# A change to a kernel

A Trainium2 kernel in Tile for eight cores. Each change is traced through the code before it is run; then its result is given, and at the end why.

## The inputs

From the reference program:

~~~python
kernel_name = 'mk_sandwich_d2_jaxref_r8_bbb123'
~~~

The reference program's inputs, by name, type and shape, before any split over the cores:

~~~text
L0_attn_x: bfloat16 [8, 512, 128]
L0_attn_wq: bfloat16 [128, 128]
L0_attn_bq: bfloat16 [128]
L0_attn_wk: bfloat16 [128, 128]
L0_attn_bk: bfloat16 [128]
L0_attn_wv: bfloat16 [128, 128]
L0_attn_bv: bfloat16 [128]
L0_attn_wo: bfloat16 [128, 128]
L0_attn_bo: bfloat16 [128]
L0_ffn_W_fc: bfloat16 [512, 128]
L0_ffn_ln_w: bfloat16 [512]
L0_ffn_ln_b: bfloat16 [512]
L0_ffn_W_proj: bfloat16 [128, 512]
L1_attn_Wq: bfloat16 [16, 128, 64]
L1_attn_Wk: bfloat16 [16, 128, 64]
L1_attn_Wv: bfloat16 [16, 128, 64]
L1_attn_Wo: bfloat16 [1024, 128]
L1_attn_gamma: bfloat16 [128]
L1_attn_beta: bfloat16 [128]
L1_ffn_Wq: bfloat16 [128, 128]
L1_ffn_bq: bfloat16 [128]
L1_ffn_Wk: bfloat16 [128, 128]
L1_ffn_bk: bfloat16 [128]
L1_ffn_Wv: bfloat16 [128, 128]
L1_ffn_bv: bfloat16 [128]
L1_ffn_Wo: bfloat16 [128, 128]
L1_ffn_bo: bfloat16 [128]
L1_ffn_router_w: bfloat16 [128, 1]
L1_ffn_router_b: bfloat16 [1]
L1_ffn_W1: bfloat16 [4, 128, 512]
L1_ffn_b1: bfloat16 [4, 512]
L1_ffn_W2: bfloat16 [4, 512, 128]
L1_ffn_b2: bfloat16 [4, 128]
L1_ffn_ln1_g: bfloat16 [128]
L1_ffn_ln1_b: bfloat16 [128]
L1_ffn_ln2_g: bfloat16 [128]
L1_ffn_ln2_b: bfloat16 [128]
~~~

## The kernel

This version passes the check below.

~~~python
from concourse import mybir
import concourse.bass as bass
dt = mybir.dt
A = mybir.AluOpType
F = mybir.ActivationFunctionType
ET = mybir.EngineType
X = mybir.AxisListType.X
BF = dt.bfloat16
FP = dt.float32
NT = 4
SC8 = 8.0 ** -0.5
SC64 = 0.125
Z_HI = 1e30
Z_LO = 1e-30
LAT = {"A": 80, "V": 130, "P": 110, "E": 210}
WARM = 8000.0
TICK = 3413.0
DUTY = 0.5
TABLE = 1283
def input_shard_spec():
    return {"L0_attn_x": (("core_a", "core_b", "hbm"), None, None)}
def V(d, n=False):
    return ("op", "V", d, n, None)
def PL(d, n=False):
    return ("op", "P", d, n, None)
def PE(d, n=False, w=1.0):
    return ("op", "E", d, n, w)
def AC(d, n=False, tab=None):
    return ("op", "A", d, n, tab)
class Task:
    def __init__(self, gen, prio):
        self.gen, self.prio, self.t, self.all = gen, prio, 0.0, 0.0
        self.req = None
class Order:
    def __init__(self, banks, slots, limits, filler):
        self.filler = filler
        self.pe = []
        self.slots = [[0.0, t] for t in slots]
        self.halves = [[[0.0, b[:, 0:512]], [0.0, b[:, 512:1024]]] for b in banks]
        self.full = banks
        self.lim = limits
        self.used = {k: 0 for k in limits}
        self.held = {}
        self.free = {"A": 0.0, "V": 0.0, "P": 0.0, "E": 0.0}
        self.ev = {}
        self.tab = "E"
        self.tasks = []
        self.now = 0.0
        self.log = []
    def add(self, gen, prio):
        t = Task(gen, prio)
        self.tasks.append(t)
        self.resume(t, None)
    def resume(self, t, val):
        try:
            t.req = t.gen.send(val)
        except StopIteration:
            t.req = None
            self.tasks.remove(t)
    def take(self, kind, now):
        busy = {id(h) for hs in self.held.values() for h in hs}
        if kind == "S":
            for i in sorted(range(len(self.full)), key=lambda i: max(h[0] for h in self.halves[i])):
                hs = self.halves[i]
                if not any(id(h) in busy for h in hs):
                    b = self.full[i]
                    self.held[id(b)] = hs
                    return max(h[0] for h in hs), b
            return None
        fr = [(id(hs[1 - k]) not in busy, max(h[0], now), i, k) for i, hs in enumerate(self.halves)
              for k, h in enumerate(hs) if id(h) not in busy]
        if not fr:
            return None
        _, ft, i, k = min(fr)
        h = self.halves[i][k]
        self.held[id(h[1])] = [h]
        return ft, h[1]
    def settle(self, force):
        moved = True
        while moved:
            moved = False
            for t in sorted(self.tasks, key=lambda t: t.prio):
                r = t.req
                while r is not None and t in self.tasks:
                    k = r[0]
                    if k == "wait":
                        if not all(n in self.ev for n in r[1]):
                            break
                        t.t = max([t.t] + [self.ev[n] for n in r[1]])
                        self.resume(t, None)
                    elif k == "slot":
                        if not self.slots or (t.t > self.now + 1500 and not force):
                            break
                        self.slots.sort(key=lambda b: b[0])
                        ft, b = self.slots.pop(0)
                        t.t = max(t.t, ft)
                        self.resume(t, b)
                    elif k == "unslot":
                        self.slots.append([t.t, r[1]])
                        self.resume(t, None)
                    elif k == "set":
                        self.ev[r[1]] = t.t
                        self.resume(t, None)
                    elif k == "sync":
                        t.t = max(t.t, t.all)
                        self.resume(t, None)
                    elif k == "bank":
                        if self.used[r[1]] >= self.lim[r[1]] or (t.t > self.now + 200 and not force):
                            break
                        got = self.take(r[1], t.t)
                        if got is None:
                            break
                        self.used[r[1]] += 1
                        t.t = max(t.t, got[0])
                        self.resume(t, got[1])
                    elif k == "free":
                        self.used[r[1]] -= 1
                        for h in self.held.pop(id(r[2])):
                            h[0] = t.t
                        self.resume(t, None)
                    else:
                        break
                    moved = True
                    r = t.req
    def keep_warm(self, t0):
        if "zer" not in self.ev or t0 < self.ev["zer"] or self.free["E"] > t0 - 40:
            return False
        self.pe = [p for p in self.pe if p[0] > t0 - TICK]
        if sum(p[1] for p in self.pe) > (DUTY if t0 > WARM else 1.0) * TICK:
            return False
        busy = {id(h) for hs in self.held.values() for h in hs}
        fr = [h for hs in self.halves for h in hs if id(h) not in busy and h[0] < t0 - 300]
        if not fr:
            return False
        h = min(fr, key=lambda h: h[0])
        d = 215 if t0 > WARM else 427
        self.filler(h[1])
        self.free["E"] = t0 + d
        self.pe.append((t0, d))
        self.log.append((t0, d, "E", 99))
        return True
    def run(self):
        while self.tasks:
            self.settle(False)
            cands = {}
            for t in self.tasks:
                r = t.req
                if r[0] == "op":
                    cands.setdefault(r[1], []).append((t, r[2], r[4]))
                elif r[0] == "any":
                    e = min(r[1], key=lambda e: max(self.free[e], t.t) + r[1][e])
                    cands.setdefault(e, []).append((t, r[1][e], None))
            if not cands:
                self.settle(True)
                if not any(t.req[0] in ("op", "any") for t in self.tasks):
                    if self.tasks:
                        raise RuntimeError("stuck: " + str([(t.prio, t.req) for t in self.tasks]))
                continue
            best = None
            for e, cs in cands.items():
                t0 = max(self.free[e], min(c[0].t for c in cs))
                if best is None or t0 < best[0]:
                    best = (t0, e)
            t0, e = best
            if self.keep_warm(t0):
                continue
            c = min((c for c in cands[e] if c[0].t <= t0), key=lambda c: (c[0].prio, c[0].t))
            t, dur, tab = c
            start = t0
            if e == "E":
                dur *= 0.55 if start > WARM else 1.0
                self.pe.append((start, dur * tab))
            elif tab is not None and tab != self.tab:
                start += TABLE
                self.tab = tab
            fin = start + dur
            self.free[e] = fin
            self.log.append((start, dur, e, t.prio))
            self.now = t0
            nodep = t.req[0] == "op" and t.req[3]
            t.all = max(t.all, fin + LAT[e])
            t.t = max(t.t, start) if nodep else max(t.t, fin + LAT[e])
            self.resume(t, e)
class Net:
    def __init__(self, tc, ins, pools, banks):
        self.tc = tc
        self.nc = tc.nc
        self.ins = ins
        self.c, self.w, self.s, self.bp, self.pt = pools
        self.banks = banks
        self.k = 0
    def load(self):
        nc, c, ins = self.nc, self.c, self.ins
        W = self.W = {}
        xr = ins["L0_attn_x"].rearrange("b (t p) d -> p (b t) d", p=128)
        self.xin = [c.tile([128, 128], BF, name=f"xin{t}") for t in range(NT)]
        def ld(key, shape, src, eng=None):
            tl = c.tile(shape, BF, name="w_" + key)
            (eng or nc.sync).dma_start(out=tl[:], in_=src)
            W[key] = tl
        def col(key, name, eng=None):
            ld(key, [128, 1], ins[name].rearrange("(p o) -> p o", o=1), eng)
        def bc(key, name, n):
            src = ins[name]
            if len(src.shape) == 2:
                src = src.rearrange("a b -> (a b)")
            ld(key, [128, n], src.rearrange("(o n) -> o n", o=1).broadcast_to([128, n]))
        nc.sync.dma_start(out=self.xin[0][:], in_=xr[:, 0, :])
        nc.scalar.dma_start(out=self.xin[1][:], in_=xr[:, 1, :])
        ld("wk", [128, 128], ins["L0_attn_wk"][:, :])
        ld("wq", [128, 128], ins["L0_attn_wq"][:, :], nc.scalar)
        col("bk", "L0_attn_bk")
        col("bq", "L0_attn_bq", nc.scalar)
        nc.sync.dma_start(out=self.xin[2][:], in_=xr[:, 2, :])
        ld("wv", [128, 128], ins["L0_attn_wv"][:, :], nc.scalar)
        bc("bv", "L0_attn_bv", 128)
        nc.scalar.dma_start(out=self.xin[3][:], in_=xr[:, 3, :])
        ld("wfc", [128, 4, 128], ins["L0_ffn_W_fc"].rearrange("(c p) d -> p c d", p=128))
        ld("wo", [128, 128], ins["L0_attn_wo"][:, :])
        ld("wpj", [128, 4, 128], ins["L0_ffn_W_proj"].rearrange("o (c p) -> o c p", p=128))
        self.bz = c.tile([128, 2816], BF, name="bz")
        ro = 0
        self.brow, self.bsrc = {}, []
        for key, name, n in (("bo", "L0_attn_bo", 128), ("b2o", "L1_ffn_bo", 128), ("b2", "L1_ffn_b2", 512), ("b1", "L1_ffn_b1", 2048)):
            src = ins[name]
            if len(src.shape) == 2:
                src = src.rearrange("a b -> (a b)")
            self.bsrc.append((ro, n, src.rearrange("(o n) -> o n", o=1)))
            self.brow[key] = self.bz[:, ro:ro + n]
            ro += n
        self.ld, self.col, self.bc = ld, col, bc
    def load_late(self):
        nc, ins = self.nc, self.ins
        ld, col, bc = self.ld, self.col, self.bc
        ld("lnw", [128, 4], ins["L0_ffn_ln_w"].rearrange("(c p) -> p c", p=128))
        ld("lnb", [128, 4], ins["L0_ffn_ln_b"].rearrange("(c p) -> p c", p=128))
        for k in "qkv":
            ld("w1" + k, [128, 16, 64], ins["L1_attn_W" + k].rearrange("h d e -> d h e"))
        ld("w1o", [128, 8, 128], ins["L1_attn_Wo"].rearrange("(c p) d -> p c d", p=128))
        bc("gam", "L1_attn_gamma", 128)
        bc("bet", "L1_attn_beta", 128)
        for k in "qkvo":
            ld("w2" + k, [128, 128], ins["L1_ffn_W" + k][:, :])
        col("b2q", "L1_ffn_bq")
        col("b2k", "L1_ffn_bk")
        bc("b2v", "L1_ffn_bv", 128)
        bc("rw", "L1_ffn_router_w", 128)
        bc("rb", "L1_ffn_router_b", 1)
        for k in ("ln1_g", "ln1_b", "ln2_g", "ln2_b"):
            bc(k, "L1_ffn_" + k, 128)
        ld("W1", [128, 4, 512], ins["L1_ffn_W1"].rearrange("e d f -> d e f"))
        ld("W2", [128, 16, 128], ins["L1_ffn_W2"].rearrange("e (c p) d -> p (e c) d", p=128))
    def rows(self):
        for ro, n, src in self.bsrc:
            self.nc.sync.dma_start(out=self.bz[0:1, ro:ro + n], in_=src)
    def alloc_consts(self):
        c = self.c
        self.sts = [c.tile([128, 9], FP, name=f"st{i}") for i in range(20)]
        self.sti = [0, 0]
        self.nhalf = c.tile([128, 1], FP, name="nhalf")
        self.idf = c.tile([128, 128], FP, name="idf")
        self.idb = c.tile([128, 128], BF, name="idb")
        self.hm = c.tile([128, 4, 128], BF, name="hm")
        self.ones = c.tile([128, 128], BF, name="ones")
        self.onef = c.tile([128, 128], FP, name="onef")
        self.zer = c.tile([128, 512], BF, name="zer")
        self.e0 = c.tile([128, 128], BF, name="e0")
        self.io4 = c.tile([128, 4], FP, name="io4")
        self.rz = c.tile([128, 192], FP, name="rz")
        self.rbf = c.tile([128, 1], FP, name="rbf")
        self.warm = c.tile([128, 1], FP, name="warm")
        self.av = [c.tile([128, 16, 9], BF, name=f"ava{t}") for t in range(NT)]
        self.bv = [c.tile([128, 16, 65], BF, name=f"bva{t}") for t in range(NT)]
        self.cv = [c.tile([128, 16, 9], BF, name=f"cva{t}") for t in range(NT)]
    def consts_v(self):
        nc = self.nc
        yield V(60)
        nc.vector.memset(self.nhalf[:], -0.5)
        yield ("set", "nh")
        for i in range(4):
            yield from self.st_init(i)
        yield ("set", "st")
        yield V(200, True)
        nc.vector.memset(self.ones[:], 1.0)
        yield V(300, True)
        nc.vector.memset(self.zer[:], 0.0)
        yield ("set", "zer")
        for t in range(NT):
            yield V(60, True)
            nc.vector.memset(self.av[t][:, :, 8:9], 1.0)
        yield ("set", "av")
        yield ("wait", ["h1"])
        yield V(100)
        h4 = self.c.tile([128, 4], FP, name="h4")
        nc.vector.tensor_reduce(out=h4[:], in_=self.h1[:].rearrange("p (g m) -> p m g", m=4), axis=X, op=A.add)
        yield AC(520)
        nc.scalar.activation(out=self.hm[:], in_=h4[:].unsqueeze(2).broadcast_to([128, 4, 128]), func=F.Copy)
        yield ("set", "hm")
        for i in range(4, 20):
            yield from self.st_init(i)
        yield ("set", "st2")
    def st_init(self, i):
        nc, st = self.nc, self.sts[i]
        yield V(60, True)
        nc.vector.memset(st[:, 6:8], 0.0)
        yield V(60, True)
        nc.vector.memset(st[:, 8:9], 128 * (1e-3 if i >= 16 else 1e-5))
    def table(self):
        yield ("wait", ["nh"])
        yield AC(1500)
        self.nc.scalar.activation(out=self.warm[:], in_=self.nhalf[:], func=F.Exp)
    def consts_p(self):
        nc, c = self.nc, self.c
        yield PL(200)
        nc.gpsimd.memset(self.idf[:], 1.0)
        yield PL(200)
        nc.gpsimd.affine_select(out=self.idf[:], in_=self.idf[:], pattern=[[1, 128]], compare_op=A.is_equal,
                                fill=0.0, base=0, channel_multiplier=-1)
        yield PL(180)
        nc.gpsimd.tensor_copy(out=self.idb[:], in_=self.idf[:])
        yield ("set", "id")
        h1 = self.h1 = c.tile([128, 16], FP, name="h1")
        yield PL(60)
        nc.gpsimd.memset(h1[:], 1.0)
        yield PL(100)
        nc.gpsimd.affine_select(out=h1[:], in_=h1[:], pattern=[[-8, 16]], compare_op=A.is_ge,
                                fill=0.0, base=0, channel_multiplier=1)
        yield PL(100)
        nc.gpsimd.affine_select(out=h1[:], in_=h1[:], pattern=[[8, 16]], compare_op=A.is_ge,
                                fill=0.0, base=7, channel_multiplier=-1)
        yield ("set", "h1")
        yield PL(200)
        nc.gpsimd.memset(self.e0[:], 0.0)
        yield PL(100)
        nc.gpsimd.memset(self.e0[0:1, :], 1.0)
        for h in range(2):
            yield PL(750)
            nc.gpsimd.memset(self.bz[:, h * 1408:h * 1408 + 1408].bitcast(FP), 0.0)
        self.rows()
        self.load_late()
        yield ("set", "late")
        yield PL(200)
        nc.gpsimd.memset(self.onef[:], 1.0)
        for e in range(4):
            yield PL(60)
            nc.gpsimd.memset(self.io4[:, e:e + 1], float(e))
        for t in range(NT):
            yield PL(80)
            nc.gpsimd.memset(self.bv[t][:, :, 64:65], 1.0)
            yield PL(80)
            nc.gpsimd.memset(self.cv[t][:, :, 8:9], 1.0)
        yield ("wait", ["c0"])
        yield PL(124)
        nc.gpsimd.tensor_copy(out=self.rbf[:], in_=self.W["rb"][:])
    def ffn_weights(self):
        nc, c, W = self.nc, self.c, self.W
        self.q = {}
        yield ("wait", ["id", "fw", "late"])
        for key in ("wfc", "wpj"):
            if key == "wpj":
                yield ("wait", ["a3"])
            w = W[key]
            rs = c.tile([128, 1], FP, name="rs" + key)
            ab = self.bp.tile([128, 512], BF, name="ab")
            wf = w[:].rearrange("p a b -> p (a b)")
            yield AC(480)
            nc.scalar.activation(out=ab[:], in_=wf, func=F.Abs, accum_out=rs[:])
            ps = yield ("bank", "M")
            yield PE(50)
            nc.tensor.matmul(out=ps[:, 0:1], lhsT=self.onef[:], rhs=rs[:], start=True, stop=True)
            th = c.tile([128, 2], FP, name="th" + key)
            yield V(70)
            nc.vector.tensor_scalar(out=th[:, 0:1], in0=ps[:, 0:1], scalar1=0.5 / 65536, scalar2=0.5e-6, op0=A.mult, op1=A.add)
            yield ("free", "M", ps)
            yield V(70)
            nc.vector.tensor_scalar(out=th[:, 1:2], in0=th[:, 0:1], scalar1=-1.0, scalar2=None, op0=A.mult)
            ng = self.bp.tile([128, 512], BF, name="ng")
            yield V(263)
            nc.vector.tensor_scalar(out=ng[:], in0=wf, scalar1=th[:, 1:2], scalar2=None, op0=A.is_lt)
            tq = c.tile([128, 4, 128], BF, name="tq" + key)
            yield V(600)
            nc.vector.scalar_tensor_tensor(out=tq[:].rearrange("p a b -> p (a b)"), in0=wf,
                                           scalar=th[:, 0:1], in1=ng[:], op0=A.is_gt, op1=A.subtract)
            bk = yield ("bank", "M")
            pb = bk.bitcast(BF)
            yield PE(400)
            for k in range(4):
                nc.tensor.transpose(out=pb[:, k * 128:(k + 1) * 128], in_=tq[:, k, :], identity=self.idb[:])
            tt = c.tile([128, 4, 128], BF, name="tt" + key)
            yield from self.copy(tt[:].rearrange("p a b -> p (a b)"), pb[:, 0:512], 512, True)
            yield ("free", "M", bk)
            self.q[key] = tt
            yield ("set", key)
        lwf = c.tile([128, 4], FP, name="lwf")
        yield V(70)
        nc.vector.tensor_copy(out=lwf[:], in_=W["lnw"][:])
        wps = c.tile([128, 4, 129], BF, name="wps")
        yield PL(60)
        nc.gpsimd.memset(wps[:, :, 128:129], 1.0)
        lbb = c.tile([128, 4, 128], BF, name="lbb")
        for k in range(4):
            yield V(130)
            nc.vector.tensor_scalar(out=wps[:, k, 0:128], in0=self.q["wpj"][:, k, :], scalar1=lwf[:, k:k + 1], scalar2=None, op0=A.mult)
            yield V(130)
            nc.vector.tensor_scalar(out=lbb[:, k, :], in0=self.ones[:], scalar1=W["lnb"][:, k:k + 1], scalar2=None, op0=A.mult)
        self.wps = wps
        ub = c.tile([128, 2, 128], FP, name="ub")
        ps = yield ("bank", "M")
        yield PE(900)
        for k in range(4):
            nc.tensor.matmul(out=ps[:, 0:128], lhsT=self.ones[:], rhs=wps[:, k, 0:128], start=(k == 0), stop=(k == 3))
        for k in range(4):
            nc.tensor.matmul(out=ps[:, 128:256], lhsT=lbb[:, k, :], rhs=self.q["wpj"][:, k, :], start=(k == 0), stop=(k == 3),
                             skip_group_check=True)
        yield from self.copy(ub[:].rearrange("p a b -> p (a b)"), ps[:, 0:256], 256)
        yield ("free", "M", ps)
        self.u, self.bb = ub[:, 0, :], ub[:, 1, :]
        yield ("set", "ffw")
    def copy(self, out, src, n, bf=False):
        e = yield ("any", {"V": 65 + n * (0.52 if bf else 1.04), "A": 52 + n / 1.2})
        if e == "V":
            self.nc.vector.tensor_copy(out=out, in_=src)
        else:
            self.nc.scalar.activation(out=out, in_=src, func=F.Copy)
    def stats(self, src, eps):
        nc, s = self.nc, self.s
        if eps == 1e-3:
            st = self.sts[16 + self.sti[1] % 4]
            self.sti[1] += 1
        else:
            st = self.sts[self.sti[0] % 16]
            self.sti[0] += 1
        yield V(202)
        nc.vector.bn_stats(out=st[:, 0:6], in_=src)
        mv = s.tile([128, 2], FP, name="mv")
        yield V(78)
        nc.vector.bn_aggr(out=mv[:], in_=st[:])
        r = yield from self.rstd(mv[:, 1:2])
        return mv[:, 0:1], r
    def rstd(self, var):
        r = self.s.tile([128, 1], FP, name="r")
        yield PL(505)
        self.nc.gpsimd.tensor_tensor(out=r[:], in0=var, in1=self.nhalf[:], op=A.pow)
        return r[:, 0:1]
    def norm(self, out, src, m, r):
        yield V(256)
        self.nc.vector.tensor_scalar(out=out, in0=src, scalar1=m, scalar2=r, op0=A.subtract, op1=A.mult)
    def resid_ln(self, x, src, name):
        nc, s = self.nc, self.s
        t0, n0 = x
        m, r = yield from self.stats(src, 1e-5)
        no = self.w.tile([128, 1], FP, name=name + "n")
        yield PL(70, True)
        nc.gpsimd.tensor_tensor(out=no[:], in0=m, in1=r, op=A.mult)
        if n0 is not None:
            yield PL(70, True)
            nc.gpsimd.tensor_tensor(out=no[:], in0=no[:], in1=n0, op=A.add)
        to = self.w.tile([128, 128], FP, name=name)
        yield V(263)
        nc.vector.scalar_tensor_tensor(out=to[:], in0=src, scalar=r, in1=t0, op0=A.mult, op1=A.add)
        return to[:], no[:, 0:1]
    def transpose_b(self, src_bf, name):
        nc = self.nc
        bk = yield ("bank", "M")
        pb = bk.bitcast(BF)
        yield PE(107)
        nc.tensor.transpose(out=pb[:, 0:128], in_=src_bf, identity=self.idb[:])
        o = self.w.tile([128, 128], BF, name=name)
        yield from self.copy(o[:], pb[:, 0:128], 128, True)
        yield ("free", "M", bk)
        return o
    def transpose_f(self, src, name):
        nc = self.nc
        bk = yield ("bank", "M")
        yield PE(213)
        nc.tensor.transpose(out=bk[:, 0:128], in_=src, identity=self.idf[:])
        o = self.w.tile([128, 128], BF, name=name)
        yield from self.copy(o[:], bk[:, 0:128], 128)
        yield ("free", "M", bk)
        return o
    def qkv8(self, xT, pre, t):
        nc, W = self.nc, self.W
        p = "w" if pre == "a" else "w2"
        b = "b" if pre == "a" else "b2"
        va = (self.av if pre == "a" else self.cv)[t]
        ps = yield ("bank", "M")
        yield PE(321)
        nc.tensor.matmul(out=ps[:, 0:128], lhsT=W[p + "q"][:], rhs=xT[:], start=True, stop=True)
        nc.tensor.matmul(out=ps[:, 128:256], lhsT=W[p + "k"][:], rhs=xT[:], start=True, stop=True)
        nc.tensor.matmul(out=ps[:, 256:384], lhsT=xT[:], rhs=W[p + "v"][:], start=True, stop=True)
        kT = self.w.tile([128, 128], BF, name=f"{pre}kT{t}")
        yield V(230, True)
        nc.vector.tensor_scalar(out=kT[:], in0=ps[:, 128:256], scalar1=W[b + "k"][:, 0:1], scalar2=None, op0=A.add)
        qm = self.w.tile([128, 4, 128], BF, name=f"{pre}qm{t}")
        yield V(640, True)
        nc.vector.scalar_tensor_tensor(out=qm[:], in0=ps[:, 0:128].unsqueeze(1).broadcast_to([128, 4, 128]),
                                       scalar=W[b + "q"][:, 0:1], in1=self.hm[:], op0=A.add, op1=A.mult)
        yield ("sync",)
        yield V(200)
        nc.vector.tensor_tensor(out=va[:, :, 0:8], in0=ps[:, 256:384].rearrange("p (h e) -> p h e", e=8),
                                in1=W[b + "v"][:].rearrange("p (h e) -> p h e", e=8), op=A.add)
        yield ("free", "M", ps)
        return qm, kT, va
    def opened(self, key):
        nc = self.nc
        if key not in self.ost:
            self.ost[key] = True
            n = self.on[key]
            o = yield ("bank", "O")
            yield PE(30 + n * 0.6)
            nc.tensor.matmul(out=o[:, 0:n], lhsT=self.zer[:, 0:128], rhs=self.zer[:, 0:n], start=True, stop=False, skip_group_check=True)
            self.o[key] = o
            yield ("set", f"open{key}")
        else:
            yield ("wait", [f"open{key}"])
        return self.o[key]
    def unit8(self, ok, off, q, k, r, diag, waits, done):
        nc = self.nc
        yield ("wait", waits)
        pt = yield ("slot",)
        sp = yield ("bank", "S")
        qm, kT, va = self.qkv[q][0], self.qkv[k][1], self.qkv[k][2]
        yield PE(450, w=0.5)
        for i in range(2):
            r0 = 32 * (2 * r + i)
            nc.tensor.matmul(out=sp[:, i * 512:i * 512 + 512], lhsT=kT[r0:r0 + 32, :],
                             rhs=qm[r0:r0 + 32, :, :].rearrange("p a b -> p (a b)"), start=True, stop=True)
        yield AC(904, False, "E")
        nc.scalar.activation(out=pt[:].rearrange("p a b -> p (a b)"), in_=sp[:], func=F.Exp, scale=SC8)
        yield ("free", "S", sp)
        if diag:
            yield PL(1060)
            nc.gpsimd.affine_select(out=pt[:], in_=pt[:], pattern=[[0, 8], [1, 128]], compare_op=A.is_ge,
                                    fill=0.0, base=0, channel_multiplier=-1)
        o = yield from self.opened(ok)
        yield PE(300, w=0.25)
        for i in range(8):
            h = r * 8 + i
            nc.tensor.matmul(out=o[:, off + h * 9:off + h * 9 + 9], lhsT=pt[:, i, :], rhs=va[:, h, :], start=False,
                             stop=False, skip_group_check=True)
        yield ("unslot", pt)
        yield ("set", done)
    def finish8(self, o, off, rzo):
        nc = self.nc
        ov = o[:, off:off + 144].rearrange("p (h e) -> p h e", e=9)
        rz = self.rz[:, rzo:rzo + 16]
        yield V(165)
        nc.vector.reciprocal(out=rz.unsqueeze(2), in_=ov[:, :, 8:9])
        at = self.s.tile([128, 128], BF, name="at")
        yield V(202)
        nc.vector.tensor_tensor(out=at[:].rearrange("p (h e) -> p h e", e=8), in0=ov[:, :, 0:8],
                                in1=rz.unsqueeze(2).broadcast_to([128, 16, 8]), op=A.mult)
        return at
    def project8(self, at, wo, bias, res):
        nc = self.nc
        ps = yield ("bank", "M")
        pb = ps.bitcast(BF)
        yield PE(107)
        nc.tensor.transpose(out=pb[:, 512:640], in_=at[:], identity=self.idb[:])
        aT = self.w.tile([128, 128], BF, name="aT" + str(self.nk()))
        yield from self.copy(aT[:], pb[:, 512:640], 128, True)
        yield PE(214 if res is None else 641)
        nc.tensor.matmul(out=ps[:, 0:128], lhsT=self.e0[:], rhs=bias, start=True, stop=False)
        if res is not None:
            nc.tensor.matmul(out=ps[:, 0:128], lhsT=self.idf[:], rhs=res, start=False, stop=False)
        nc.tensor.matmul(out=ps[:, 0:128], lhsT=aT[:], rhs=wo[:], start=False, stop=True)
        return ps
    def nk(self):
        self.k = (self.k + 1) % 4
        return self.k
    def l0_pre(self, t):
        yield ("wait", ["st", f"x{t}"])
        xin = self.xin[t]
        m, r = yield from self.stats(xin[:], 1e-5)
        xn = self.s.tile([128, 128], BF, name="xnb")
        yield from self.norm(xn[:], xin[:], m, r)
        yield ("wait", ["id"])
        xT = yield from self.transpose_b(xn[:], f"xTa{t}")
        yield ("wait", ["hm", "av"])
        self.qkv[("a", t)] = yield from self.qkv8(xT, "a", t)
        yield ("set", f"a{t}")
    def l0_post(self, t):
        nc = self.nc
        yield ("wait", [f"A{t}.{j}.{r}" for j in range(t + 1) for r in range(2)])
        o, off = self.o[("a", t // 3)], 144 * (t % 3)
        yield ("wait", ["st2"])
        at = yield from self.finish8(o, off, t * 16)
        yield ("set", f"fa{t}")
        if t >= 2:
            yield ("wait", [f"fa{k}" for k in range(3 * (t // 3), t + 1)])
            yield ("free", "O", o)
        ps = yield from self.project8(at, self.W["wo"], self.brow["bo"], None)
        self.x1[t] = yield from self.resid_ln((self.xin[t][:], None), ps[:, 0:128], f"x1_{t}")
        yield ("free", "M", ps)
        x1 = self.x1[t][0]
        m, r = yield from self.stats(x1, 1e-5)
        xn = self.s.tile([128, 128], BF, name="xnb")
        yield from self.norm(xn[:], x1, m, r)
        fT = yield from self.transpose_b(xn[:], f"fT{t}")
        yield ("wait", ["wfc"])
        ps = yield ("bank", "M")
        yield PE(428)
        for k in range(4):
            nc.tensor.matmul(out=ps[:, k * 128:(k + 1) * 128], lhsT=self.q["wfc"][:, k, :], rhs=fT[:], start=True, stop=True)
        self.gp[t] = ps
        yield ("set", f"gp{t}")
    def l0_gelu(self, ts):
        nc = self.nc
        yield ("wait", [f"gp{t}" for t in ts])
        for t in ts:
            g = self.w.tile([128, 4, 128], BF, name=f"g{t}")
            yield AC(478, True, "G")
            nc.scalar.activation(out=g[:].rearrange("p a b -> p (a b)"), in_=self.gp[t], func=F.Gelu)
            self.g[t] = g
        yield ("sync",)
        for t in ts:
            yield ("free", "M", self.gp[t])
            yield ("set", f"g{t}")
    def l0_ffn(self, t):
        nc, s = self.nc, self.s
        yield ("wait", [f"g{t}", "ffw"])
        g = self.g[t]
        ps = yield ("bank", "M")
        yield PE(430, True)
        for k in range(4):
            nc.tensor.matmul(out=ps[:, 0:129], lhsT=g[:, k, :], rhs=self.wps[:, k, :], start=(k == 0), stop=(k == 3))
        g2 = self.bp.tile([128, 4, 128], BF, name="g2")
        yield V(330)
        nc.vector.tensor_tensor(out=g2[:], in0=g[:], in1=g[:], op=A.mult)
        nm = s.tile([128, 1], FP, name="nm")
        yield V(70, True)
        nc.vector.tensor_scalar(out=nm[:], in0=ps[:, 128:129], scalar1=-1.0 / 512, scalar2=None, op0=A.mult)
        yield PE(110)
        for k in range(4):
            nc.tensor.matmul(out=ps[:, 129:130], lhsT=g2[:, k, :], rhs=self.ones[:, 0:1], start=False, stop=(k == 3), skip_group_check=True)
        e2 = s.tile([128, 1], FP, name="e2")
        yield V(70)
        nc.vector.tensor_scalar(out=e2[:], in0=ps[:, 129:130], scalar1=1.0 / 512, scalar2=1e-5, op0=A.mult, op1=A.add)
        var = s.tile([128, 1], FP, name="var")
        yield V(70)
        nc.vector.scalar_tensor_tensor(out=var[:], in0=nm[:], scalar=nm[:, 0:1], in1=e2[:], op0=A.mult, op1=A.subtract, reverse1=True)
        t1 = s.tile([128, 128], FP, name="t1")
        yield V(263, True)
        nc.vector.scalar_tensor_tensor(out=t1[:], in0=self.u, scalar=nm[:, 0:1], in1=ps[:, 0:128], op0=A.mult, op1=A.add)
        r = yield from self.rstd(var[:])
        yield ("sync",)
        yield ("free", "M", ps)
        y = s.tile([128, 128], FP, name="y")
        yield V(263)
        nc.vector.scalar_tensor_tensor(out=y[:], in0=t1[:], scalar=r, in1=self.bb, op0=A.mult, op1=A.add)
        self.x2[t] = yield from self.resid_ln(self.x1[t], y[:], f"x2_{t}")
        W = self.W
        m, r = yield from self.stats(self.x2[t][0], 1e-5)
        xn = self.w.tile([128, 128], FP, name=f"xn3_{t}")
        yield from self.norm(xn[:], self.x2[t][0], m, r)
        self.xn3[t] = xn
        xT = yield from self.transpose_f(xn[:], f"xT3{t}")
        res = []
        for k in "qk":
            o = self.w.tile([128, 8, 128], BF, name=f"b{k}T{t}")
            res.append(o)
        va = self.bv[t]
        self.b[t] = (res[0], res[1], va)
        for hf in range(2):
            for i in range(2):
                yield from self.proj64("qk"[i], hf, xT, res[i])
            yield ("sync",)
            yield ("set", f"b{t}.{hf}")
        wv = W["w1v"][:].rearrange("p h e -> p (h e)")
        for hf in range(2):
            ps = yield ("bank", "M")
            yield PE(428)
            nc.tensor.matmul(out=ps, lhsT=xT[:], rhs=wv[:, hf * 512:(hf + 1) * 512], start=True, stop=True)
            yield from self.copy(va[:, hf * 8:hf * 8 + 8, 0:64], ps.rearrange("p (h e) -> p h e", e=64), 512)
            yield ("free", "M", ps)
            yield ("set", f"bv{t}.{hf}")
    def proj64(self, k, hf, xT, o):
        nc = self.nc
        wv = self.W["w1" + k][:].rearrange("p h e -> p (h e)")
        ps = yield ("bank", "M")
        yield PE(428)
        for i in range(4):
            cc = hf * 4 + i
            nc.tensor.matmul(out=ps[:, i * 128:(i + 1) * 128], lhsT=wv[:, cc * 128:(cc + 1) * 128], rhs=xT[:], start=True, stop=True)
        yield from self.copy(o[:, hf * 4:hf * 4 + 4, :].rearrange("p a b -> p (a b)"), ps, 512)
        yield ("free", "M", ps)
    def unit64(self, t, entries, name, waits):
        nc = self.nc
        yield ("wait", waits)
        slot = yield ("slot",)
        sp = yield ("bank", "S")
        qT = self.b[t][0]
        n = len(entries)
        yield PE(107 * n)
        for i, (j, cc) in enumerate(entries):
            for sd in range(2):
                nc.tensor.matmul(out=sp[:, sd * 512 + i * 128:sd * 512 + (i + 1) * 128], lhsT=self.b[j][1][64 * sd:64 * sd + 64, cc, :],
                                 rhs=qT[64 * sd:64 * sd + 64, cc, :], start=True, stop=True)
        pt = slot[:].rearrange("p (a b) c -> p a b c", a=2)
        yield AC(52 + n * 213, False, "E")
        nc.scalar.activation(out=pt[:, :, 0:n, :].rearrange("p a b c -> p a (b c)"),
                             in_=sp[:].rearrange("p (a b) -> p a b", a=2)[:, :, 0:n * 128], func=F.Exp, scale=SC64)
        yield ("free", "S", sp)
        d = [i for i, (j, cc) in enumerate(entries) if j == t]
        if d:
            a, b = d[0], d[-1] + 1
            assert d == list(range(a, b))
            yield PL(60 + 256 * (b - a))
            nc.gpsimd.affine_select(out=pt[:, :, a:b, :], in_=pt[:, :, a:b, :], pattern=[[0, 2], [0, b - a], [1, 128]],
                                    compare_op=A.is_ge, fill=0.0, base=0, channel_multiplier=-1)
        hqs = sorted({cc // 2 for j, cc in entries})
        yield ("wait", [f"bv{j}.{cc // 4}" for j, cc in entries])
        os = {}
        for hq in hqs:
            os[hq] = yield from self.opened(("b", t, hq))
        yield PE(108 * n + 60)
        for i, (j, cc) in enumerate(entries):
            o = os[cc // 2]
            for sd in range(2):
                hl = (cc % 2) * 2 + sd
                nc.tensor.matmul(out=o[:, hl * 65:hl * 65 + 65], lhsT=pt[:, sd, i, :], rhs=self.b[j][2][:, cc * 2 + sd, :],
                                 start=False, stop=False, skip_group_check=True)
        yield ("unslot", slot)
        yield ("set", name)
    def plan64(self, t):
        out = []
        for P in range(2):
            ccs = range(P * 4, P * 4 + 4)
            if t == 0:
                us = [[(0, cc) for cc in ccs]]
            elif t == 2:
                us = [[(j, cc) for j in (0, 1) for cc in ccs[0:2]], [(j, cc) for j in (0, 1) for cc in ccs[2:4]], [(2, cc) for cc in ccs]]
            else:
                us = [[(j, cc) for j in (j0, j0 + 1) for cc in ccs[h:h + 2]] for h in (0, 2) for j0 in range(0, t + 1, 2)]
            out.append(us)
        return out
    def l1_tasks(self, sch, t, prio):
        done = [[], [], [], []]
        for hq in range(4):
            self.on[("b", t, hq)] = 260
        for P, us in enumerate(self.plan64(t)):
            for ui, ent in enumerate(us):
                nm = f"B{t}.{P}.{ui}"
                for hq in {cc // 2 for j, cc in ent}:
                    done[hq].append(nm)
                sch.add(self.unit64(t, ent, nm, [f"b{j}.{P}" for j in {j for j, cc in ent} | {t}]), prio)
        self.at1[t] = self.w.tile([128, 16, 64], BF, name=f"at1_{t}")
        for hq in range(4):
            sch.add(self.l1_norm(t, hq, done[hq]), prio - 1)
        sch.add(self.l1_post(t), 3 + t)
    def l1_norm(self, t, hq, waits):
        nc = self.nc
        yield ("wait", waits)
        o = self.o[("b", t, hq)]
        at = self.at1[t]
        ov = o[:, 0:260].rearrange("p (h e) -> p h e", e=65)
        rzo = 64 + t * 16 + hq * 4
        rz = self.rz[:, rzo:rzo + 4]
        yield V(100)
        nc.vector.reciprocal(out=rz.unsqueeze(2), in_=ov[:, :, 64:65])
        yield V(335)
        nc.vector.tensor_tensor(out=at[:, hq * 4:hq * 4 + 4, :], in0=ov[:, :, 0:64],
                                in1=rz.unsqueeze(2).broadcast_to([128, 4, 64]), op=A.mult)
        yield ("free", "O", o)
        yield ("set", f"N{t}.{hq}")
    def l1_post(self, t):
        nc, s, W = self.nc, self.s, self.W
        av = self.at1[t][:].rearrange("p h e -> p (h e)")
        ps = aT = None
        for hf in range(2):
            yield ("wait", [f"N{t}.{2 * hf}", f"N{t}.{2 * hf + 1}"])
            bk = yield ("bank", "M")
            pb = bk.bitcast(BF)
            yield PE(428)
            for k in range(4):
                nc.tensor.transpose(out=pb[:, k * 128:(k + 1) * 128], in_=av[:, (hf * 4 + k) * 128:(hf * 4 + k + 1) * 128], identity=self.idb[:])
            aT = self.w.tile([128, 512], BF, name=f"aT1_{t}_{hf}")
            yield from self.copy(aT[:], pb[:, 0:512], 512, True)
            yield ("free", "M", bk)
            if hf == 0:
                ps = yield ("bank", "M")
                yield PE(427)
                nc.tensor.matmul(out=ps[:, 0:128], lhsT=self.idf[:], rhs=self.xn3[t][:], start=True, stop=False)
            yield PE(428)
            for k in range(4):
                nc.tensor.matmul(out=ps[:, 0:128], lhsT=aT[:, k * 128:(k + 1) * 128], rhs=W["w1o"][:, hf * 4 + k, :], start=False, stop=(hf == 1 and k == 3))
        y = ps[:, 0:128]
        m, r = yield from self.stats(y, 1e-3)
        z = yield from self.affine(y, m, r, W["gam"][:], W["bet"][:], "z")
        yield ("free", "M", ps)
        self.x3[t] = yield from self.resid_ln(self.x2[t], z[:], f"x3_{t}")
        m, r = yield from self.stats(self.x3[t][0], 1e-5)
        xn = self.w.tile([128, 128], FP, name=f"xn4_{t}")
        yield from self.norm(xn[:], self.x3[t][0], m, r)
        u3 = self.w.tile([128, 128], FP, name=f"u3_{t}")
        yield PL(430, True)
        nc.gpsimd.tensor_scalar(out=u3[:], in0=self.x3[t][0], scalar1=self.x3[t][1], scalar2=None, op0=A.subtract)
        self.u3[t] = u3
        self.xn4[t] = xn
        xT = yield from self.transpose_f(xn[:], f"xT4{t}")
        self.qkv[("c", t)] = yield from self.qkv8(xT, "c", t)
        yield ("set", f"c{t}")
    def affine(self, y, m, r, g, b, name):
        nc, s = self.nc, self.s
        t1 = s.tile([128, 128], FP, name="t1")
        yield V(263)
        nc.vector.scalar_tensor_tensor(out=t1[:], in0=y, scalar=m, in1=g, op0=A.subtract, op1=A.mult)
        z = s.tile([128, 128], FP, name=name)
        yield V(263)
        nc.vector.scalar_tensor_tensor(out=z[:], in0=t1[:], scalar=r, in1=b, op0=A.mult, op1=A.add)
        return z
    def l2_post(self, t, res):
        nc, s, W = self.nc, self.s, self.W
        yield ("wait", [f"C{t}.{j}.{r}" for j in range(4) for r in range(2)])
        o, off = self.o[("c", t // 3)], 144 * (t % 3)
        at = yield from self.finish8(o, off, 128 + t * 16)
        ps = yield from self.project8(at, W["w2o"], self.brow["b2o"], self.xn4[t][:])
        y = ps[:, 0:128]
        m, r = yield from self.stats(y, 1e-5)
        xp = yield from self.affine(y, m, r, W["ln1_g"][:], W["ln1_b"][:], "xp")
        yield ("free", "M", ps)
        xT = yield from self.transpose_f(xp[:], f"xT5{t}")
        self.xT5[t] = xT
        self.xp[t] = xp
        yield ("set", f"xp{t}")
        h = self.w.tile([128, 16, 128], BF, name=f"h{t}")
        for hf in range(2):
            sp = yield ("bank", "S")
            yield PE(1712)
            for i in range(8):
                ec = hf * 8 + i
                e, cc = divmod(ec, 4)
                nc.tensor.matmul(out=sp[:, i * 128:(i + 1) * 128], lhsT=self.brow["b1"][:, ec * 128:(ec + 1) * 128], rhs=self.e0[:], start=True, stop=False)
                nc.tensor.matmul(out=sp[:, i * 128:(i + 1) * 128], lhsT=W["W1"][:, e, cc * 128:(cc + 1) * 128], rhs=xT[:], start=False, stop=True)
            hv = h[:, hf * 8:hf * 8 + 8, :].rearrange("p a b -> p (a b)")
            en = yield ("any", {"V": 1131, "A": 904})
            if en == "A":
                nc.scalar.activation(out=hv, in_=sp[:], func=F.Relu)
            else:
                nc.vector.tensor_scalar(out=hv, in0=sp[:], scalar1=0.0, scalar2=None, op0=A.max)
            yield ("free", "S", sp)
        ps = yield ("bank", "M")
        yield PE(2140)
        nc.tensor.matmul(out=ps, lhsT=self.e0[:], rhs=self.brow["b2"], start=True, stop=False, skip_group_check=True)
        for ec in range(16):
            e = ec // 4
            nc.tensor.matmul(out=ps[:, e * 128:(e + 1) * 128], lhsT=h[:, ec, :], rhs=W["W2"][:, ec, :], start=False, stop=(ec % 4 == 3), skip_group_check=True)
        yield ("wait", [f"oh{t}"])
        oh = self.oh[t]
        acc = xp
        for e in range(4):
            nx = s.tile([128, 128], FP, name="acc")
            yield V(263)
            nc.vector.scalar_tensor_tensor(out=nx[:], in0=ps[:, e * 128:(e + 1) * 128], scalar=oh[:, e:e + 1], in1=acc[:], op0=A.mult, op1=A.add)
            acc = nx
        yield ("free", "M", ps)
        m, r = yield from self.stats(acc[:], 1e-5)
        z = yield from self.affine(acc[:], m, r, W["ln2_g"][:], W["ln2_b"][:], "z")
        m, r = yield from self.stats(z[:], 1e-5)
        n = s.tile([128, 128], FP, name="n")
        yield from self.norm(n[:], z[:], m, r)
        yield V(202)
        nc.vector.tensor_tensor(out=res[:, t, :], in0=n[:], in1=self.u3[t][:], op=A.add)
    def router(self, t):
        nc, s, W = self.nc, self.s, self.W
        yield ("wait", [f"xp{t}"])
        xp = self.xp[t]
        kt = s.tile([128, 128], FP, name="kt")
        key = s.tile([128, 1], FP, name="key")
        yield V(280)
        nc.vector.tensor_tensor_reduce(out=kt[:], in0=xp[:], in1=W["rw"][:], op0=A.mult, op1=A.add, scale=1.0,
                                       scalar=self.rbf[:, 0:1], accum_out=key[:])
        ki = s.tile([128, 1], dt.int32, name="ki")
        yield V(69)
        nc.vector.tensor_copy(out=ki[:], in_=key[:])
        gt = s.tile([128, 1], FP, name="gt")
        yield V(69)
        nc.vector.tensor_tensor(out=gt[:], in0=ki[:], in1=key[:], op=A.is_gt)
        fl = s.tile([128, 1], dt.int32, name="fl")
        yield V(69)
        nc.vector.tensor_tensor(out=fl[:], in0=ki[:], in1=gt[:], op=A.subtract)
        yield V(69)
        nc.vector.tensor_scalar(out=fl[:], in0=fl[:], scalar1=3, scalar2=None, op0=A.bitwise_and)
        ef = s.tile([128, 1], FP, name="ef")
        yield V(69)
        nc.vector.tensor_copy(out=ef[:], in_=fl[:])
        oh = s.tile([128, 4], FP, name="oh")
        yield V(131)
        nc.vector.tensor_scalar(out=oh[:], in0=self.io4[:], scalar1=ef[:, 0:1], scalar2=None, op0=A.is_equal)
        self.oh[t] = oh
        yield ("set", f"oh{t}")
    def filler(self, bank):
        self.nc.tensor.matmul(out=bank, lhsT=self.zer[:, 0:128], rhs=self.zer[:], start=True, stop=True)
    def fresh(self):
        for k in ("gp", "x1", "g", "x2", "xn3", "b", "x3", "u3", "xn4", "xT5", "xp", "oh", "at1"):
            setattr(self, k, [None] * NT)
        self.qkv, self.o, self.ost, self.on = {}, {}, {}, {}
    def run(self, res):
        self.fresh()
        self.alloc_consts()
        nc = self.nc
        sch = Order(self.banks, self.pt, {"S": 2, "O": 3, "M": 4}, self.filler)
        self.sch = sch
        for t in range(NT):
            sch.ev[f"x{t}"] = 2200.0 + 150 * t
        sch.ev["fw"] = 7000.0
        sch.add(self.consts_v(), 0)
        sch.add(self.consts_p(), 0)
        sch.add(self.table(), 0)
        for t in range(NT):
            sch.add(self.l0_pre(t), 1 + t)
        sch.add(self.ffn_weights(), 8)
        for t in range(NT):
            for j in range(t + 1):
                for r in range(2):
                    sch.add(self.unit8(("a", t // 3), 144 * (t % 3), ("a", t), ("a", j), r, j == t, [f"a{t}", f"a{j}"], f"A{t}.{j}.{r}"), 10 + t)
            sch.add(self.l0_post(t), 3 + t)
        sch.add(self.l0_gelu((0, 1)), 0)
        sch.add(self.l0_gelu((2, 3)), 0)
        for t in range(NT):
            sch.add(self.l0_ffn(t), 3 + t)
            self.l1_tasks(sch, t, 20 + 2 * t)
        for k in "ac":
            self.on[(k, 0)], self.on[(k, 1)] = 432, 144
        for t in range(NT):
            for j in range(NT):
                for r in range(2):
                    pr = 30 + max(t, j) if max(t, j) < 3 else (34 + t if t < 3 else 38)
                    sch.add(self.unit8(("c", t // 3), 144 * (t % 3), ("c", t), ("c", j), r, False, [f"c{t}", f"c{j}"], f"C{t}.{j}.{r}"), pr)
            sch.add(self.l2_post(t, res), 9 + t)
            sch.add(self.router(t), 9.5 + t)
        sch.run()
        print('PRED', max(sch.free.values()))
def kernel(tc, ins, outs):
    nc = tc.nc
    out = outs[0]
    with (
        tc.sbuf_pool(name="c", bufs=1) as c,
        tc.sbuf_pool(name="w", bufs=1) as w,
        tc.sbuf_pool(name="s", bufs=8) as s,
        tc.sbuf_pool(name="bp", bufs=2) as bp,
        tc.psum_pool(name="pp", bufs=1) as pp,
    ):
        banks = [pp.tile([128, 1024], FP, name=f"bank{i}") for i in range(4)]
        pt = [c.tile([128, 8, 128], BF, name=f"pt{i}") for i in range(10)]
        net = Net(tc, ins, (c, w, s, bp, pt), banks)
        res = c.tile([128, NT, 128], BF, name="res")
        net.load()
        with tc.manual_schedule(engines={ET.PE, ET.Activation, ET.DVE, ET.Pool}):
            net.run(res)
        every = c.tile([128, 8, NT * 128], BF, name="every")
        with tc.collective(replica_groups=[list(range(8))], shared_outs=[every[:]], sems=1) as cc:
            (recv,) = cc.sems
            cc.remote_dma_broadcast_einops(every[:], res[:].rearrange("p t d -> p (t d)"), remote_sem=recv, repeat="R p f -> S p R f")
            cc.wait_inc(recv, 16, acquire=[every[:]])
        ov = out.rearrange("b (t p) d -> p b t d", p=128)
        for b in range(8):
            eng = nc.sync if b % 2 == 0 else nc.scalar
            eng.dma_start(out=ov[:, b, :, :], in_=every[:, b, :].rearrange("p (t d) -> p t d", t=NT))
~~~

## The check

Each version is built for the chip and then run in the instruction-level simulator with its race detector on. The run must end, and the outputs must be finite and agree with the reference within bounds. A version can fail by a data race, a semaphore race, a deadlock, NaN or inf, wrong values, a read of memory that it has not written, or a refusal by the build. The simulator fills memory that was never written with NaN and refuses most reads of bytes that still belong to an earlier tile. Tile gives a tile its slot at its first write; tiles of one tag take their slots in the order in which the code first writes them, while other ready work may be reordered; a deadlock over slots is found when the kernel is built.

## Change 1, to the kernel above

~~~diff
--- before.py
+++ after.py
@@ -260,7 +260,7 @@
         self.nhalf = c.tile([128, 1], FP, name="nhalf")
         self.idf = c.tile([128, 128], FP, name="idf")
         self.idb = c.tile([128, 128], BF, name="idb")
-        self.hm = c.tile([128, 4, 128], BF, name="hm")
+        self.hm = c.tile([128, 16, 128], BF, name="hm")
         self.ones = c.tile([128, 128], BF, name="ones")
         self.onef = c.tile([128, 128], FP, name="onef")
         self.zer = c.tile([128, 512], BF, name="zer")
@@ -290,11 +290,10 @@
             nc.vector.memset(self.av[t][:, :, 8:9], 1.0)
         yield ("set", "av")
         yield ("wait", ["h1"])
-        yield V(100)
-        h4 = self.c.tile([128, 4], FP, name="h4")
-        nc.vector.tensor_reduce(out=h4[:], in_=self.h1[:].rearrange("p (g m) -> p m g", m=4), axis=X, op=A.add)
-        yield AC(520)
-        nc.scalar.activation(out=self.hm[:], in_=h4[:].unsqueeze(2).broadcast_to([128, 4, 128]), func=F.Copy)
+        for i in range(2):
+            yield AC(905, True)
+            nc.scalar.activation(out=self.hm[:, 8 * i:8 * i + 8, :], in_=self.h1[:, 8 * i:8 * i + 8].unsqueeze(2).broadcast_to([128, 8, 128]), func=F.Copy)
+        yield ("sync",)
         yield ("set", "hm")
         for i in range(4, 20):
             yield from self.st_init(i)
@@ -491,10 +490,14 @@
         kT = self.w.tile([128, 128], BF, name=f"{pre}kT{t}")
         yield V(230, True)
         nc.vector.tensor_scalar(out=kT[:], in0=ps[:, 128:256], scalar1=W[b + "k"][:, 0:1], scalar2=None, op0=A.add)
-        qm = self.w.tile([128, 4, 128], BF, name=f"{pre}qm{t}")
-        yield V(640, True)
-        nc.vector.scalar_tensor_tensor(out=qm[:], in0=ps[:, 0:128].unsqueeze(1).broadcast_to([128, 4, 128]),
-                                       scalar=W[b + "q"][:, 0:1], in1=self.hm[:], op0=A.add, op1=A.mult)
+        qb = self.w.tile([128, 128], BF, name=f"{pre}qb{t}")
+        yield V(258)
+        nc.vector.tensor_scalar(out=qb[:], in0=ps[:, 0:128], scalar1=W[b + "q"][:, 0:1], scalar2=None, op0=A.add)
+        qm = self.w.tile([128, 16, 128], BF, name=f"qm{t}")
+        for i in range(2):
+            yield V(602, True)
+            nc.vector.tensor_tensor(out=qm[:, 8 * i:8 * i + 8, :], in0=qb[:].unsqueeze(1).broadcast_to([128, 8, 128]),
+                                    in1=self.hm[:, 8 * i:8 * i + 8, :], op=A.mult)
         yield ("sync",)
         yield V(200)
         nc.vector.tensor_tensor(out=va[:, :, 0:8], in0=ps[:, 256:384].rearrange("p (h e) -> p h e", e=8),
@@ -520,11 +523,10 @@
         pt = yield ("slot",)
         sp = yield ("bank", "S")
         qm, kT, va = self.qkv[q][0], self.qkv[k][1], self.qkv[k][2]
-        yield PE(450, w=0.5)
+        yield PE(854)
         for i in range(2):
-            r0 = 32 * (2 * r + i)
-            nc.tensor.matmul(out=sp[:, i * 512:i * 512 + 512], lhsT=kT[r0:r0 + 32, :],
-                             rhs=qm[r0:r0 + 32, :, :].rearrange("p a b -> p (a b)"), start=True, stop=True)
+            nc.tensor.matmul(out=sp[:, i * 512:i * 512 + 512], lhsT=kT[:],
+                             rhs=qm[:, 8 * r + 4 * i:8 * r + 4 * i + 4, :].rearrange("p a b -> p (a b)"), start=True, stop=True)
         yield AC(904, False, "E")
         nc.scalar.activation(out=pt[:].rearrange("p a b -> p (a b)"), in_=sp[:], func=F.Exp, scale=SC8)
         yield ("free", "S", sp)
@@ -823,8 +825,10 @@
         self.xT5[t] = xT
         self.xp[t] = xp
         yield ("set", f"xp{t}")
-        h = self.w.tile([128, 16, 128], BF, name=f"h{t}")
+        hs = []
         for hf in range(2):
+            h = yield ("slot",)
+            hs.append(h)
             sp = yield ("bank", "S")
             yield PE(1712)
             for i in range(8):
@@ -832,7 +836,7 @@
                 e, cc = divmod(ec, 4)
                 nc.tensor.matmul(out=sp[:, i * 128:(i + 1) * 128], lhsT=self.brow["b1"][:, ec * 128:(ec + 1) * 128], rhs=self.e0[:], start=True, stop=False)
                 nc.tensor.matmul(out=sp[:, i * 128:(i + 1) * 128], lhsT=W["W1"][:, e, cc * 128:(cc + 1) * 128], rhs=xT[:], start=False, stop=True)
-            hv = h[:, hf * 8:hf * 8 + 8, :].rearrange("p a b -> p (a b)")
+            hv = h[:].rearrange("p a b -> p (a b)")
             en = yield ("any", {"V": 1131, "A": 904})
             if en == "A":
                 nc.scalar.activation(out=hv, in_=sp[:], func=F.Relu)
@@ -844,7 +848,9 @@
         nc.tensor.matmul(out=ps, lhsT=self.e0[:], rhs=self.brow["b2"], start=True, stop=False, skip_group_check=True)
         for ec in range(16):
             e = ec // 4
-            nc.tensor.matmul(out=ps[:, e * 128:(e + 1) * 128], lhsT=h[:, ec, :], rhs=W["W2"][:, ec, :], start=False, stop=(ec % 4 == 3), skip_group_check=True)
+            nc.tensor.matmul(out=ps[:, e * 128:(e + 1) * 128], lhsT=hs[ec // 8][:, ec % 8, :], rhs=W["W2"][:, ec, :], start=False, stop=(ec % 4 == 3), skip_group_check=True)
+        for h in hs:
+            yield ("unslot", h)
         yield ("wait", [f"oh{t}"])
         oh = self.oh[t]
         acc = xp
~~~

### Trace

1. Hunks in order.
 - `hm` grows from [128,4,128] to [128,16,128] bf16, 1024 to 4096 bytes per partition.
 - `consts_v` drops `h4` and its `tensor_reduce`. Two ScalarE copies fill `hm` from `h1`, then `("sync",)`, then `set hm`.
 - `qkv8` adds tile `{pre}qb{t}` [128,128]. `qm` becomes [128,16,128] under the name `qm{t}`, without `pre`, and is filled by two VectorE products.
 - `unit8` uses all 128 rows of `kT` and heads `8r+4i..+4` of `qm`, writing `sp` halves i=0,1.
 - `l2_post` removes `h{t}` [128,16,128] and takes two entries of the `pt` slot list, returned by `unslot` after the W2 matmuls.

2. Space per partition. `hm` adds 3072 bytes. Eight old `qm` tiles of 1024 (8192) become four tags of 4096 (16384), adding 8192. Eight `qb` tiles of 256 add 2048. Four `h{t}` of 4096 remove 16384, and `h4` goes too. The sum is 13312 − 16384 = −3072 bytes before `h4`, so the build needs less SBUF than before.

3. Is `hm` fully written and correct? `h1` starts at 1.0. Its first select keeps p − 8h >= 0, and its second keeps 7 + 8h − p >= 0, so `h1[p,h]` is 1 exactly when p//8 = h. For i=0 the copy writes heads 0..7, for i=1 heads 8..15, each from `h1[:, 8i:8i+8]` stretched over 128 columns. `[128,8]` unsqueezed to `[128,8,1]` and broadcast matches the output shape. All 16 × 128 columns are written. `yield ("wait", ["h1"])` puts both copies after the `gpsimd` selects in trace order, and Tile adds the cross-engine wait. `h4` has no other reader.

4. Is the query operand legal and equal? `qb` takes PSUM `ps[:, 0:128]` plus the [P,1] bf16 scalar, one PSUM tensor input, output in SBUF. The two products read `qb` (middle dim broadcast) and `hm`, both SBUF from partition 0, so the two-quadrant hang the Trainium skill describes for VectorE does not arise. `qb` is rounded to bf16 and then multiplied by 0 or 1, which is exact; before, (q+b)·mask was rounded once. The stored values agree. The VectorE read-after-write on `qb` needs a semaphore, as the Trainium skill's DRAIN warning says; the tiles are Tile's and it emits one.

5. Do heads line up? Before, strip 2r+i of 32 rows held heads 4(2r+i)..+3, and mask g chose one. Now column block i takes `qm` heads 8r+4i..+4. r=0,i=0: 0..3; r=0,i=1: 4..7; r=1,i=1: 12..15. `pt[:, x, :]` is therefore head 8r+x, and the consumer uses `h = r * 8 + i`. The 128-row contraction adds only masked zeros outside the eight rows of the head. Each output is 512 fp32, one 2 KiB bank, and the two halves are two banks, so neither `start=True` clears the other's bits.

6. The shared tag `qm{t}`, with `bufs=1`: does the "c" tile's first write come before the last read of the "a" tile in issue order? That could be a cycle under `manual_schedule`. Readers of the "a" tile are `unit8` with q=("a",t), named `A{t}.j.r`; other units use index 1 or 2 of that tuple as `k`. The "c" write lies in `l1_post(t)`, after waits on `N{t}.0..3`. Those need `B{t}.*`, whose waits include `b{t}.P`; that is set by `l0_ffn(t)` after `g{t}`, after `gp{t}`, set by `l0_post(t)`, which starts with waits on every `A{t}.{j}.{r}`. A unit sets that event after its score matmuls are emitted. So every reader is already emitted for t=0, t=1 and t=3 alike, and the VectorE write waits only on earlier TensorE work.

7. Slots for the hidden layer. `h` is [128,8,128]; `hv` is [128,1024], matching `sp[:]`. Hidden block ec reads `hs[ec // 8][:, ec % 8, :]`: 0 gives (0,0), 7 gives (0,7), 8 gives (1,0), 15 gives (1,7). `hs` holds two distinct slots since the first is not returned before the second is popped. `unslot` follows `yield PE(2140)` and the emission of all 17 matmuls, so a later exp into that tile is emitted after its readers and Tile orders it.

8. Can the Python scheduler jam on slots? Four `l2_post` tasks hold at most 8 of 10. `l2_post(t)` begins after `C{t}.j.r` for all four j, which requires every `c{j}`; hence all `l1_post` tasks are past `qkv8`, and all B units are done with their O banks returned by `l1_norm`. What remains is C units, `l2_post` and `router`. A posted task wanting a second slot holds one, so four such tasks leave six slots to C units, which give theirs back.

9. Can those C units be blocked by an O or S bank? O needs at most `("c",0)` and `("c",1)`, below the limit of 3. S is held only by a task that already has its slot and frees it after one exp or relu. M is held in `project8` or during W2; neither asks for a slot or an S bank while holding it. With the M banks drained, two O halves leave at least two whole banks for S. No cycle closes.

10. Earlier phases have no new holder: slots go only to `unit8` and `unit64` until then. Costs changed (`PE(854)` against `450, w=0.5`, different V and A times), so the greedy order moves. A C unit may hold a slot while it waits in `opened` for an O bank, while B units need slots; B priorities 20 to 26 are served before 30 and up in `settle`. The chain of this order cannot be run by hand, so a small `stuck` risk stays open.

11. The rotating `s` tags keep their per-task counts; no new tile enters that pool. The filler matmul still takes only halves nobody holds.

12. Weighing: no fault found. The riskiest new access is the "c" write of `qm{t}` over the "a" tile, closed by `yield ("wait", [f"A{t}.{j}.{r}" ...])` at the head of `l0_post`; next is the slot reuse, closed by `unslot` after the W2 loop. The remaining doubt is a scheduler stall from shifted timings. Forecast: it passes.

Verdict before the run: it passes the check (chance of passing: 88 in 100).

### Result

The version passed the check.

## Why change 1 passed

A near version deadlocked:

~~~text
concourse.bass_interp.DeadlockException: Deadlock detected!
Tile h0_2212 (needed by I-2316, InstActivation from kernel.py::840) is waiting for a slot of tag 'h0' (without tag= or offset=, a tile's tag is its name) of pool 'w' (bufs=1); all of that tag's slots are held by h0_2107.
If the tiles on a line above must be live at the same time, raise bufs= for their tag or give some of them another tag.
Core 0, ins I-2319, InstActivation from kernel.py::840 deadlocked waiting for instruction I-2316, InstActivation from kernel.py::840 to start in instruction I-2319
[cut]
~~~

From that version to this one:

~~~diff
--- before.py
+++ after.py
@@ -826,6 +826,8 @@
         self.xp[t] = xp
         yield ("set", f"xp{t}")
-        h = self.w.tile([128, 16, 128], BF, name=f"h{t % 2}")
+        hs = []
         for hf in range(2):
+            h = yield ("slot",)
+            hs.append(h)
             sp = yield ("bank", "S")
             yield PE(1712)
@@ -835,5 +837,5 @@
                 nc.tensor.matmul(out=sp[:, i * 128:(i + 1) * 128], lhsT=self.brow["b1"][:, ec * 128:(ec + 1) * 128], rhs=self.e0[:], start=True, stop=False)
                 nc.tensor.matmul(out=sp[:, i * 128:(i + 1) * 128], lhsT=W["W1"][:, e, cc * 128:(cc + 1) * 128], rhs=xT[:], start=False, stop=True)
-            hv = h[:, hf * 8:hf * 8 + 8, :].rearrange("p a b -> p (a b)")
+            hv = h[:].rearrange("p a b -> p (a b)")
             en = yield ("any", {"V": 1131, "A": 904})
             if en == "A":
@@ -847,5 +849,7 @@
         for ec in range(16):
             e = ec // 4
-            nc.tensor.matmul(out=ps[:, e * 128:(e + 1) * 128], lhsT=h[:, ec, :], rhs=W["W2"][:, ec, :], start=False, stop=(ec % 4 == 3), skip_group_check=True)
+            nc.tensor.matmul(out=ps[:, e * 128:(e + 1) * 128], lhsT=hs[ec // 8][:, ec % 8, :], rhs=W["W2"][:, ec, :], start=False, stop=(ec % 4 == 3), skip_group_check=True)
+        for h in hs:
+            yield ("unslot", h)
         yield ("wait", [f"oh{t}"])
         oh = self.oh[t]
~~~

The change could most easily have broken at the hidden layer of `l2_post`. The near version wrote `h = self.w.tile([128, 16, 128], BF, name=f"h{t % 2}")`, so two values of `t` shared tag `h0` in pool `w` with `bufs=1`. The scheduler in `Order` knew nothing of that tag. It may therefore emit the second task's Relu while the first task's W2 matmuls are still to be emitted. The message fits this: `h0_2212`, needed by an `InstActivation`, waits for the slot held by `h0_2107`, and the activations listed stand in one fixed ScalarE order. That the missing reader is a later W2 matmul is likely; the message does not name it.

This version makes the buffer a resource of the scheduler. `h = yield ("slot",)` pops one of ten fixed `pt` tiles. `yield ("unslot", h)` returns it only after the loop reading `hs[ec // 8][:, ec % 8, :]` has been emitted. A later writer is thus emitted behind the readers and waits only on earlier work.

The shared `qm{t}` tag carries the same risk, but each index has one "a" and one "c" tile, and `yield ("wait", [f"A{t}.{j}.{r}" ...])` in `l0_post` puts all "a" readers ahead of the "c" write.

On a chip. No chip run of this version is shown, and a pass in the simulator leaves that open.

The trace in hindsight. The forecast was right. Step 7 decided it, by placing `unslot` after the emission of the W2 matmuls; step 6 closed the other shared tag by the event chain.

Step 9 is right that neither `project8` nor W2 asks for a slot or an S bank while holding M, but its list of M holders is incomplete: `transpose_f` in `l2_post` takes an M bank too, and it asks for neither as well. Its "With the M banks drained" is true but not shown there: W2's holder waits for `oh{t}` from `router`, which takes no bank, so M does drain.

Step 10 left a `stuck` stop open, unproved by hand; the pass settles it for this schedule. Step 2's total recounts: 3072 + 8192 + 2048 − 16384 = −3072 bytes.

To carry over. When a change under a manual schedule lets two tasks share a one-slot tile tag, check that some event or scheduler resource puts every read of the first tile ahead of the second tile's first write in emission order.
